# A change to a kernel

A Trainium2 kernel in raw Bass. Each change is traced through the code before it is run; then its result is given, and at the end why.

## The inputs

The reference program's inputs, by name, type and shape:

~~~text
x: float32 [6250, 256]
src: int32 [100000]
dst: int32 [100000]
edge_attr_20: float32 [100000, 20]
L0_gnn_Wf1: float32 [20, 256]
L0_gnn_bf1: float32 [256]
L0_gnn_Wf2: float32 [256, 256]
L0_gnn_bf2: float32 [256]
L0_gnn_Wu1: float32 [256, 256]
L0_gnn_bu1: float32 [256]
L0_gnn_Wu2: float32 [256, 256]
L0_gnn_bu2: float32 [256]
L0_gnn_gamma: float32 [256]
L0_gnn_beta: float32 [256]
L0_mix_Wqkv: float32 [256, 768]
L0_mix_Wproj: float32 [256, 256]
L0_mix_bproj: float32 [256]
L0_mix_ln_g: float32 [256]
L0_mix_ln_b: float32 [256]
L0_mix_Wg1: float32 [256, 64]
L0_mix_bg1: float32 [64]
L0_mix_Wg2: float32 [64, 256]
L0_mix_bg2: float32 [256]
L0_ffn_W_fx: float32 [256, 512]
L0_ffn_b_fx: float32 [512]
L0_ffn_W_x: float32 [256, 512]
L0_ffn_b_x: float32 [512]
L0_ffn_W_slice: float32 [64, 64]
L0_ffn_b_slice: float32 [64]
L0_ffn_W_q: float32 [64, 64]
L0_ffn_W_k: float32 [64, 64]
L0_ffn_W_v: float32 [64, 64]
L0_ffn_W_out: float32 [512, 256]
L0_ffn_b_out: float32 [256]
L0_ffn_temperature: float32 [1, 8, 1, 1]
~~~

## The kernel

This version passes the check below. Parts that the changes do not touch are left out, as marked.

~~~python
from contextlib import ExitStack
import concourse.bass as bass
from concourse import mybir
from concourse.alu_op_type import AluOpType as ALU
F32 = mybir.dt.float32
F32R = mybir.dt.float32r
I32 = mybir.dt.int32
ACT = mybir.ActivationFunctionType
X = mybir.AxisListType.X
ds = bass.ds
P = 128
NODES, C = 6250, 256
CB = C // P
NT = -(-NODES // P)
TAIL = NODES - (NT - 1) * P
NPAD = NT * P
GT = 7
NG = NT // GT
# ... lines 19 to 26 left out
PAD_SRC = NODES + P
ROWS = -(-(PAD_SRC + 1) // P) * P
TABLES = 2
MH, MD = 8, 32
GH = C // 4
FH, FD, FG = 8, 64, 64
HG = FH * FG
HGB = HG // P
EPS = 1e-5
BIAS_ROWS = 33
XW = C + 2
# ... lines 38 to 47 left out
        self.raw = sb(name + "_raw", [P, NT, 6], F32)
        self.mean = sb(name + "_mean", [P, NT], F32)
        self.rstd = sb(name + "_rstd", [P, NT], F32)
        self.tmp = sb(name + "_tmp", [P, 3, NT], F32)
def combine_moments(nc, dve, m, t0, n, step, base):
# ... lines 53 to 55 left out
    nc.vector.tensor_tensor(s, half(1), half(4), ALU.add).then_inc(step, 1)
    nc.vector.tensor_tensor(d, half(1), half(4), ALU.subtract).then_inc(step, 1)
    nc.vector.tensor_tensor(q, half(2), half(5), ALU.add).then_inc(step, 1)
    dve.wait_ge(step, base + 3)
    nc.vector.tensor_scalar(cut(m.mean), s, 0.5, None, ALU.mult).then_inc(step, 1)
    nc.vector.scalar_tensor_tensor(out=d, in0=d, scalar=0.25, in1=d, op0=ALU.mult,
                                   op1=ALU.mult).then_inc(step, 1)
    nc.vector.tensor_scalar(q, q, 1.0 / C, EPS, ALU.mult, ALU.add).then_inc(step, 1)
    dve.wait_ge(step, base + 6)
    nc.vector.tensor_tensor(cut(m.rstd), q, d, ALU.add).then_inc(step, 1)
MOMENT_STEPS = 7
def first_layernorm(nc, sem, sb, g):
    parts = [(12 * k, 12) for k in range(4)] + [(NT - 1, 1)]
    x = sb("x_rows_a", [P, NT, C], F32)
    xn = sb("xn_a", [P, NT, C], F32)
    ones_f = sb("ones_f", [BIAS_ROWS, P], F32)
    x_in = [sem(f"x_in{k}") for k in range(len(parts))]
    tail_clear = sem("a_tail_clear")
    stats = sem("a_stats")
    step = sem("a_step")
# ... lines 76 to 80 left out
    zero_ready = sem("a_zero_ready")
# ... lines 82 to 87 left out
    width = g.zeros.shape[1]
    m = g.mom
    last = len(parts) - 1
    with nc.Block() as block:
        @block.sync
        def _(sp):
            for k, (t0, n) in enumerate(parts[:-1]):
                sp.dma_start(x[:, t0:t0 + n, :], split_rows(g.x_dram, t0, n)).then_inc(x_in[k], 16)
            sp.wait_ge(tail_clear, 1)
            sp.dma_start(x[0:TAIL, NT - 1, :], g.x_dram[(NT - 1) * P:NODES, :]).then_inc(x_in[last], 16)
            for k, (t0, n) in enumerate(parts):
# ... lines 99 to 104 stand in the diff
            nc.gpsimd.memset(g.ident[:], 0.0).then_inc(filled, 1)
            nc.gpsimd.memset(g.earlier[:], 1.0).then_inc(filled, 1)
            pool.wait_ge(filled, 2)
            nc.gpsimd.affine_select(out=g.ident[:], in_=g.ident[:], compare_op=ALU.not_equal, fill=1.0,
                                    base=0, pattern=[[-1, P]], channel_multiplier=1)
            nc.gpsimd.affine_select(out=g.earlier[:], in_=g.earlier[:], compare_op=ALU.is_gt, fill=0.0,
                                    base=0, pattern=[[-1, P]], channel_multiplier=1)
            nc.gpsimd.iota(g.trash_i[:], pattern=[[0, 1]], base=TRASH, channel_multiplier=1)
        @block.scalar
        def _(act):
            with nc.allow_non_contiguous_dma(reason="bias columns: a few hundred elements"):
                for t, src in g.weights:
                    act.dma_start(t[:], src).then_inc(weights_in, 16)
            act.wait_ge(bias_clear, len(g.biases))
# ... lines 119 to 129 stand in the diff
                nc.scalar.activation(m.rstd[:, t0:t0 + n], m.rstd[:, t0:t0 + n], ACT.Sqrt).then_inc(std_ready, 1)
            act.wait_ge(weights_in, 16 * len(g.weights))
        @block.vector
        def _(dve):
            nc.vector.memset(x[:, NT - 1, :], 0.0).then_inc(tail_clear, 1)
            for whole, _, _ in g.biases:
                nc.vector.memset(whole[:], 0.0).then_inc(bias_clear, 1)
            nc.vector.memset(ones_f[:], 1.0).then_inc(ones_filled, 1)
            dve.wait_ge(ones_filled, 1)
            nc.vector.tensor_copy(g.ones2[:], ones_f[:])
            def gather_stats(k):
                t0, n = parts[k]
                dve.wait_ge(x_in[k], 16)
                for t in range(t0, t0 + n):
                    nc.vector.bn_stats(m.raw[:, t, :], x[:, t, :]).then_inc(stats, 1)
                dve.wait_ge(stats, t0 + n)
                combine_moments(nc, dve, m, t0, n, step, MOMENT_STEPS * k)
                dve.wait_ge(step, MOMENT_STEPS * (k + 1))
                dve.sem_inc(var_ready, 1)
            def normalise(k):
                t0, n = parts[k]
                dve.wait_ge(std_ready, k + 1)
                nc.vector.reciprocal(m.rstd[:, t0:t0 + n], m.rstd[:, t0:t0 + n]).then_inc(rstd_ready, 1)
                dve.wait_ge(rstd_ready, k + 1)
                for t in range(t0, t0 + n):
                    nc.vector.tensor_scalar(xn[:, t, :], x[:, t, :], m.mean[:, t:t + 1],
                                            m.rstd[:, t:t + 1], ALU.subtract, ALU.mult).then_inc(xn_ready, 1)
            for k in range(len(parts)):
                gather_stats(k)
                if k:
                    normalise(k - 1)
            normalise(last)
            dve.wait_ge(bias_in, 32 * len(g.biases))
            for k, (whole, halves, _) in enumerate(g.biases):
                low = slice(BIAS_ROWS - 1, BIAS_ROWS)
                nc.vector.tensor_copy(halves[:], whole[:]).then_inc(halved, 1)
                dve.wait_ge(halved, k + 1)
                nc.vector.tensor_tensor(halves[low, :], whole[low, :], halves[low, :].bitcast(F32), ALU.subtract)
# ... lines 168 to 171 left out
def as_row(a):
    return a.rearrange("(a n) -> a n", a=1)
# ... lines 174 to 202 left out
def bias_row(sb, g, name):
    whole = sb(name + "_row", [BIAS_ROWS, C], F32)
# ... lines 205 to 219 left out
def messages_and_attention(nc, sem, sb, g):
# ... lines 221 to 257 left out
    hid_ready = sem("e_hid_ready")
# ... lines 259 to 266 left out
    sum_ready = sem("e_sum_ready")
# ... lines 268 to 270 left out
    res = sb("res_stage", [P, GT, C], F32)
# ... lines 272 to 283 left out
    stats = sem("m_stats")
    step = sem("m_step")
# ... lines 286 to 289 left out
    folded = sem("m_folded")
# ... lines 291 to 298 left out
    def along(eng, chunk, scores=None, gram=None, context=None, output=None):
# ... lines 300 to 318 left out
    with nc.Block() as block:
        @block.sync
        def _(sp):
# ... lines 322 to 373 left out
        def _(pool):
# ... lines 375 to 411 left out
        def _(pe):
# ... lines 413 to 492 left out
            def gram(s, slot):
# ... lines 494 to 496 left out
                if 4 <= slot < 4 + GT:
# ... lines 498 to 500 left out
                    rows = rows_of(s * GT + t)
# ... lines 502 to 504 left out
                if 5 <= slot < 5 + GT:
# ... lines 506 to 509 left out
                    rows = rows_of(s * GT + t)
# ... lines 511 to 578 left out
        def _(act):
# ... lines 580 to 630 left out
            def output(s, slot):
# ... lines 632 to 637 left out
                if 5 <= slot < 7:
                    h = slot - 5
                    act.wait_ge(k_made, k0 + h + 1)
                    A.activation(hid[:, ds(h * HC, HC)], bankK[0:GH, 0:HC], ACT.Gelu,
                                 bias=g.bg1f[:, 0:1]).then_inc(k_free, 1)
                if 7 <= slot < 11:
# ... lines 644 to 646 left out
                    A.activation(gate[:, f, ds(h * HC, HC)], bankK[:, 0:HC], ACT.Sigmoid,
                                 bias=g.bg2[:, f:f + 1]).then_inc(k_free, 1)
# ... lines 649 to 653 left out
        def _(dve):
# ... lines 655 to 710 left out
            def scores(s, slot):
# ... lines 712 to 724 left out
                if slot == 9:
                    dve.wait_ge(k_free, 1 + 4 * NG)
                    for f in range(CB):
                        V.tensor_reduce(g.neg_k_max[:, f:f + 1], g.k_max[:, f, :], X, ALU.max,
                                        negate=True).then_inc(maxed, 1)
# ... lines 730 to 745 left out
            def gram(s, slot):
                if is_first(s) and slot == 0:
                    dve.wait_ge(std_ready, 1)
                if 4 <= slot < 4 + GT:
                    t = slot - 4
                    rows = rows_of(s * GT + t)
# ... lines 752 to 777 left out
            def output(s, slot):
                t0, k0 = T_OUT + T_OUT_PER * s, K_OUT + K_OUT_PER * s
                if slot < 4:
                    if slot == 0:
                        dve.wait_ge(stage_in, 16 * (2 * NG + s + 1))
# ... lines 783 to 788 left out
                if 4 <= slot < 8:
                    k = slot - 4
                    if k == 0:
                        dve.wait_ge(x_in, 16 * (s + 1) + (16 if isinstance(s, int) and s == NG - 1 else 0))
                    tiles = pair_tiles(k)
                    here = slice(tiles[0], tiles[-1] + 1)
                    V.tensor_tensor(res[:, here, :], res[:, here, :], xn[:, here, :], ALU.add).then_inc(presum_ready, 1)
                if 8 <= slot < 12:
# ... lines 797 to 801 left out
                    V.tensor_tensor(cols, bankT[:, 0:HC], cols, ALU.mult).then_inc(t_free, 1)
                if slot >= 12:
                    k = slot - 12
                    tiles = pair_tiles(k)
                    here = slice(tiles[0], tiles[-1] + 1)
                    dve.wait_ge(presum_ready, 4 * s + k + 1)
                    dve.wait_ge(k_made, k0 + 6 + k + 1)
                    V.tensor_tensor(res[:, here, :], bankK[:, 0:len(tiles) * C].rearrange("p (t c) -> p t c", c=C),
                                    res[:, here, :], ALU.add).then_inc(res_ready, 1)
                    dve.wait_ge(res_ready, 4 * s + k + 1)
                    dve.sem_inc(k_free, 1)
            dve.sem_inc(t_free, 1)
            dve.sem_inc(k_free, 1)
# ... lines 815 to 819 left out
            V.tensor_scalar(to_trash[:], src_f[:], trash_f[:, 0:1], -1.0, ALU.subtract, ALU.mult).then_inc(cols_ready, 1)
# ... lines 821 to 826 left out
            V.tensor_tensor(wf1_parts[32:64, :], wf1_raw[32:64, :], wf1_parts[32:64, :].bitcast(F32),
                            ALU.subtract).then_inc(wf1_ready, 1)
            split_attr(0, 0, 0)
            split_attr(0, 0, 1)
            for j in range(PAIRS):
                equal(0, 0, j)
# ... lines 833 to 838 stand in the diff
    res_in = sem("u_res_in")
    agg_ready = sem("u_agg_ready")
    turned = sem("u_turned")
    turn_copied = sem("u_turn_copied")
    hid_made = sem("u_hid_made")
    hid_ready = sem("u_hid_ready")
    h_made = sem("u_h_made")
    h_ready = sem("u_h_ready")
    stats = sem("u_stats")
    chain = sem("u_chain")
    norm_ready = sem("u_norm_ready")
    back_made = sem("u_back_made")
    back_ready = sem("u_back_ready")
    part = [[sb(f"part{p}{k}", [P, GT, C], F32) for k in range(TABLES)] for p in range(2)]
# ... lines 853 to 855 left out
    raw = sb("bn_raw", [P, CB, 2 * NG, 6], F32)
    mv = sb("bn_mv", [P, CB, 2], F32)
    sd = sb("bn_sd", [P, CB], F32)
    scale = sb("bn_scale", [P, CB], F32)
    shift = sb("bn_shift", [P, CB], F32)
    turn = [g.ps[0], g.ps[1]]
# ... lines 862 to 867 stand in the diff
            for s in range(NG):
                if s >= 2:
                    sp.wait_ge(turned, 4 * (s - 1))
# ... lines 871 to 876 stand in the diff
            for s in range(NG):
                pe.wait_ge(agg_ready, s + 1)
                for k in range(4):
                    if 4 * s + k >= 2:
                        pe.wait_ge(turn_copied, 4 * s + k - 1)
                    for t in range(2 * k, min(2 * k + 2, GT)):
                        for b in range(CB):
                            mm = nc.tensor.transpose(turn[k % 2][:, ds((t % 2 * CB + b) * P, P)],
                                                     part[s % 2][0][:, t, ds(b * P, P)], g.ident[:])
                    mm.then_inc(turned, 1)
                pe.wait_ge(turn_copied, 4 * s + 4)
                for w, src, bank, made, ready in ((g.wu1, aggT, ups, hid_made, hid_ready),
                                                  (g.wu2, hidT, hps, h_made, h_ready)):
                    if w is g.wu2:
                        pe.wait_ge(hid_ready, 4 * s + 4)
                    for j in range(4):
                        h, f = j // CB, j % CB
                        if 4 * s + j >= 2:
                            pe.wait_ge(ready, 4 * s + j - 1)
                        for b in range(CB):
# ... lines 897 to 902 stand in the diff
                    if 4 * s + k >= 2:
                        pe.wait_ge(back_ready, 4 * s + k - 1)
                    for t in range(2 * k, min(2 * k + 2, GT)):
                        for f in range(CB):
                            mm = nc.tensor.transpose(bps[k % 2][:, ds((t % 2 * CB + f) * P, P)],
                                                     hT[:, f, ds(s * GC + t * P, P)], g.ident[:])
                    mm.then_inc(back_made, 1)
        @block.scalar
        def _(act):
            with nc.allow_non_contiguous_dma(reason="bias columns: a few hundred elements"):
                for t, src in weights:
                    act.dma_start(t[:], src).then_inc(weights_in, 16)
            act.wait_ge(weights_in, 16 * len(weights))
            for s in range(NG):
                for k in range(4):
                    n = 2 if k < 3 else 1
                    act.wait_ge(turned, 4 * s + k + 1)
                    if s:
                        act.wait_ge(hid_made, 4 * s)
                    nc.scalar.activation(
                        aggT[:, :, ds(k * 2 * P, n * P)].rearrange("p f (t n) -> p f t n", n=P),
                        turn[k % 2][:, 0:n * C].rearrange("p (t f n) -> p f t n", f=CB, n=P),
                        ACT.Copy).then_inc(turn_copied, 1)
                for j in range(4):
                    h, f = j // CB, j % CB
                    act.wait_ge(hid_made, 4 * s + j + 1)
                    if s:
                        act.wait_ge(h_made, 4 * s)
                    nc.scalar.activation(hidT[:, f, ds(h * HC, HC)], ups[f][:, 0:HC], ACT.Silu,
                                         bias=g.bu1[:, f:f + 1]).then_inc(hid_ready, 1)
            act.wait_ge(chain, 3)
            nc.scalar.activation(sd[:], sd[:], ACT.Sqrt).then_inc(chain, 1)
            act.wait_ge(chain, 8)
            for s in range(NG):
                for f in range(CB):
# ... lines 938 to 950 stand in the diff
                    gather_sums(s + 1)
                for j in range(4):
                    h, f = j // CB, j % CB
                    dve.wait_ge(h_made, 4 * s + j + 1)
                    nc.vector.tensor_scalar(hT[:, f, ds(s * GC + h * HC, HC)], hps[f][:, 0:HC],
                                            g.bu2[:, f:f + 1], None, ALU.add).then_inc(h_ready, 1)
                    dve.wait_ge(h_ready, 4 * s + j + 1)
                    n = HC if s < NG - 1 else tail_cols(s, h)
                    nc.vector.bn_stats(raw[:, f, 2 * s + h, :],
                                       hT[:, f, ds(s * GC + h * HC, n)]).then_inc(stats, 1)
            dve.wait_ge(stats, 4 * NG)
            for f in range(CB):
# ... lines 963 to 968 stand in the diff
            nc.vector.tensor_tensor(scale[:], g.gamma[:], sd[:], ALU.mult).then_inc(chain, 1)
            dve.wait_ge(chain, 6)
            nc.vector.tensor_tensor(shift[:], mv[:, :, 0], scale[:], ALU.mult).then_inc(chain, 1)
            dve.wait_ge(chain, 7)
            nc.vector.tensor_tensor(shift[:], g.beta[:], shift[:], ALU.subtract).then_inc(chain, 1)
            dve.wait_ge(res_in, 16)
            for s in range(NG):
                for k in range(4):
                    n = 2 if k < 3 else 1
                    dve.wait_ge(back_made, 4 * s + k + 1)
# ... lines 979 to 1050 stand in the diff
    logit_made = sem("h_logit_made")
    max_ready = sem("h_max_ready")
    shifted = sem("h_shifted")
    exp_ready = sem("h_exp_ready")
    sum_ready = sem("h_sum_ready")
    inv_ready = sem("h_inv_ready")
    w_ready = sem("h_w_ready")
# ... lines 1058 to 1170 stand in the diff
    b_fx = sb("b_fx", [1, FH * FD], F32)
    w_q = sb("w_q", [FD, FD], F32)
    w_k = sb("w_k", [FD, FD], F32)
    w_v = sb("w_v", [FD, FD], F32)
    w_out = sb("w_out", [FD, FH, C], F32)
    norm = sb("norm", [P, HGB, 2], F32)
    tok = sb("tok", [P, HGB, XW], F32)
    tokT = sb("tokT", [P, CB, HG], F32)
    share = sb("share", [1, HG], F32)
    fxT = sb("fxT", [FD, HG], F32)
    qT = sb("qT", [FD, HG], F32)
    kT = sb("kT", [FD, HG], F32)
    v = sb("v", [FG, FH * FD], F32)
    at = sb("at", [FG, HG], F32)
    atT = sb("atT", [FG, HG], F32)
    neg = sb("neg", [FG, FH], F32)
    tot = sb("a_tot", [FG, FH], F32)
    oT = sb("oT", [FD, HG], F32)
    loaded = sem("i_loaded")
    vec = sem("i_vec")
    mat = sem("i_mat")
    expo = sem("i_exp")
    acc = g.ps[4:8]
    heads = lambda ap: ap.rearrange("p (h n) -> p h n", h=FH)
    wide = lambda ap: ap.unsqueeze(2).to_broadcast([FG, FH, FG])
    with nc.Block() as block:
        @block.sync
        def _(sp):
            for t, src in ((w_fx, w["ffn_W_fx"].rearrange("(b p) n -> p b n", p=P)),
                           (b_fx, w["ffn_b_fx"].rearrange("(a n) -> a n", a=1)),
                           (w_q, w["ffn_W_q"]), (w_k, w["ffn_W_k"]), (w_v, w["ffn_W_v"]),
                           (w_out, w["ffn_W_out"].rearrange("(h d) n -> d h n", h=FH))):
                sp.dma_start(t[:], src).then_inc(loaded, 16)
        @block.vector
        def _(dve):
            V = nc.vector
            for q in range(HGB):
                V.tensor_scalar(norm[:, q, 0:1], acc[q][:, C:C + 1], EPS, None, ALU.add).then_inc(vec, 1)
            dve.wait_ge(vec, 4)
            V.reciprocal(norm[:, :, 1], norm[:, :, 0]).then_inc(vec, 1)
            dve.wait_ge(vec, 5)
            for q in range(HGB):
                V.tensor_scalar(tok[:, q, :], acc[q][:, 0:XW], norm[:, q, 1:2], None, ALU.mult).then_inc(vec, 1)
            dve.wait_ge(mat, 1)
            for b in range(CB):
                V.tensor_copy(tokT[:, b, :], g.ps[b][:]).then_inc(vec, 1)
            V.tensor_copy(share[:], g.ps[2][0:1, :]).then_inc(vec, 1)
            dve.wait_ge(mat, 2)
            V.tensor_copy(fxT[:], g.ps[3][0:FD, :]).then_inc(vec, 1)
            dve.wait_ge(mat, 3)
            V.tensor_copy(qT[:], g.ps[4][0:FD, :]).then_inc(vec, 1)
            V.tensor_copy(kT[:], g.ps[5][0:FD, :]).then_inc(vec, 1)
# ... lines 1223 to 1241 left out
        def _(act):
            act.wait_ge(vec, 18)
            nc.scalar.activation(at[:], at[:], ACT.Exp, scale=float(FD) ** -0.5).then_inc(expo, 1)
        @block.tensor
        def _(pe):
# ... lines 1247 to 1286 left out
def slice_output(nc, sem, sb, g):
    made = sem("j_made")
# ... lines 1289 to 1292 left out
    with nc.Block() as block:
        @block.tensor
        def _(pe):
            for u in range(NT):
                if u % 2 == 0 and u >= 8:
                    pe.wait_ge(ready, u // 2 - 3)
                out = yps[u // 2 % 4][:, ds(u % 2 * C, C)]
                nc.tensor.matmul(out, g.ones2[:], g.b_out[:], start=True, stop=False)
                for q in range(HGB):
                    mm = nc.tensor.matmul(out, g.wT[:, q, ds(u * P, P)], g.m_out[:, q, :], start=False, stop=q == HGB - 1)
                if u % 2 or u == NT - 1:
                    mm.then_inc(made, 1)
        @block.vector
        def _(dve):
            for k in range(-(-NT // 2)):
                n = min(2, NT - 2 * k)
                dve.wait_ge(made, k + 1)
                here = g.res[:, ds(2 * k, n), :]
                nc.vector.tensor_tensor(here, yps[k % 4][:, 0:n * C].rearrange("p (t c) -> p t c", c=C), here,
                                        ALU.add).then_inc(ready, 1)
        @block.sync
        def _(sp):
            done = 0
            whole = NT - 1
            for t0 in range(0, whole, 8):
                sp.wait_ge(ready, t0 // 2 + 4)
                sp.dma_start(split_rows(g.out_dram, t0, 8), g.res[:, t0:t0 + 8, :]).then_inc(stored[0], 16)
                done += 16
            sp.wait_ge(ready, -(-NT // 2))
            sp.dma_start(g.out_dram[whole * P:NODES, :], g.res[0:TAIL, whole, :]).then_inc(stored[1], 16)
            sp.wait_ge(stored[0], done)
            sp.wait_ge(stored[1], 16)
def gps_layer(nc, w, x, attr_T, src_rows, src_cols, dst_cols, out):
    with ExitStack() as ctx:
        def sem(name):
            return ctx.enter_context(nc.semaphore(name))
        def sb(name, shape, dt):
            return ctx.enter_context(nc.sbuf_tensor(name, shape, dt))
        def scoped(stage, *args):
            with ExitStack() as inner:
                stage(nc, sem, lambda *a: inner.enter_context(nc.sbuf_tensor(*a)), *args)
# ... lines 1334 to 1338 left out
        g.sums_dram = [nc.dram_tensor(f"sums{k}", [ROWS, C], F32).ap() for k in range(TABLES)]
        g.ps = [ctx.enter_context(nc.psum_tensor(f"bank{b}", [P, 512], F32)) for b in range(8)]
        g.ident = sb("ident", [P, P], F32)
        g.earlier = sb("earlier", [P, P], F32)
        g.trash_i = sb("trash_i", [P, 1], I32)
        g.mom = Moments(sb, "mom")
        g.ones2 = sb("ones2", [BIAS_ROWS, P], F32R)
        g.biases = []
        g.bf2, g.bproj, g.b_out = (bias_row(sb, g, name) for name in ("gnn_bf2", "mix_bproj", "ffn_b_out"))
        with ExitStack() as mixing:
            sb_mix = lambda *a: mixing.enter_context(nc.sbuf_tensor(*a))
            g.weights = mixing_weights(sb_mix, g)
            g.zeros = sb_mix("zeros", [P, 1600], F32)
            g.tables_clear = sem("tables_clear")
            g.clear_count = 16 * TABLES * (ROWS // P * C // g.zeros.shape[1])
            scoped(first_layernorm, g)
            g.xT = sb_mix("xT", [P, CB, NPAD], F32)
            g.k_max = sb_mix("k_max", [P, CB, 2 * NG], F32)
            g.neg_k_max = sb_mix("neg_k_max", [P, CB], F32)
            g.k_sum = sb_mix("k_sum", [P, CB, 2 * NG], F32)
            g.k_tot = sb_mix("k_tot", [P, CB], F32)
            g.k_inv = sb_mix("k_inv", [P, CB], F32)
            g.bg1f = sb_mix("bg1f", [GH, 1], F32)
            g.wg1f = sb_mix("wg1f", [P, CB, GH], F32)
            g.head_mask = sb_mix("head_mask", [P, P], F32)
# ... lines 1364 to 1377 stand in the diff
def kernel(**inputs):
    import numpy as np
    from concourse import bacc
    from concourse.bass_utils import run_bass_kernel_spmd
    a = {k: np.asarray(v) for k, v in inputs.items()}
    attr_T = np.zeros((EF, EPAD), np.float32)
# ... lines 1384 to 1386 left out
    dst = np.zeros((EPAD,), np.int32)
# ... lines 1388 to 1395 left out
    weights["ffn_W_xT"] = np.ascontiguousarray(weights.pop("ffn_W_x").reshape(C, FH, FD).transpose(2, 1, 0))
# ... lines 1397 to 1405 left out
~~~

## The check

Each version is built for the chip and then run in the instruction-level simulator with its race detector on. The run must end, and the outputs must be finite and agree with the reference within bounds. A version can fail by a data race, a semaphore race, a deadlock, NaN or inf, wrong values, a read of memory that it has not written, or a refusal by the build. The simulator fills memory that was never written with NaN and refuses most reads of bytes that still belong to an earlier tile.

## Change 1, to the kernel above

~~~diff
--- before.py
+++ after.py
@@ -99,6 +99,11 @@
                 sp.wait_ge(xn_ready, t0 + n)
                 sp.dma_start(split_rows(g.xn_dram, t0, n), xn[:, t0:t0 + n, :]).then_inc(xn_out, 16)
             sp.wait_ge(xn_out, 16 * len(parts))
+            sp.wait_ge(zero_ready, 1)
+            for table in g.sums_dram:
+                flat = table.rearrange("(p r) c -> p (r c)", p=P)
+                for k in range(ROWS // P * C // width):
+                    sp.dma_start(flat[:, k * width:(k + 1) * width], g.zeros[:]).then_inc(g.tables_clear, 16)
         @block.gpsimd
         def _(pool):
             nc.gpsimd.memset(g.zeros[:], 0.0).then_inc(zero_ready, 1)
@@ -119,11 +124,6 @@
             for whole, _, row in g.biases:
                 for k in (0, BIAS_ROWS - 1):
                     act.dma_start(whole[k:k + 1, :], row).then_inc(bias_in, 16)
-            act.wait_ge(zero_ready, 1)
-            for table in g.sums_dram:
-                flat = table.rearrange("(p r) c -> p (r c)", p=P)
-                for k in range(ROWS // P * C // width):
-                    act.dma_start(flat[:, k * width:(k + 1) * width], g.zeros[:]).then_inc(g.tables_clear, 16)
             for k in range(len(parts)):
                 t0, n = parts[k]
                 act.wait_ge(var_ready, k + 1)
@@ -833,6 +833,23 @@
             out_rows(0, 0)
             along(dve, chunk, scores, gram, context, output)
 def update_nodes(nc, sem, sb, g):
+    w = g.w
+    wx_t = sb("wx_t", [FD, FH, C], F32)
+    w_slice = sb("w_slice", [FD, FG], F32)
+    b_x = sb("b_x", [FD, FH], F32)
+    b_slice = sb("b_slice", [1, FG], F32)
+    temp = sb("temp", [P, FH], F32)
+    inv_temp = sb("inv_temp", [P, FH], F32)
+    bias = sb("slice_bias", [1, HG], F32)
+    spread = sb("slice_bias_rows", [BIAS_ROWS, HG], F32)
+    ends = sb("slice_bias_ends", [1, BIAS_ROWS], F32)
+    fold = sem("u_fold")
+    folded = sem("u_folded")
+    row_stats = sem("u_row_stats")
+    step = sem("u_step")
+    root = sem("u_root")
+    slice_in = sem("u_slice_in")
+    m = g.mom
     parts_in = [sem(f"u_parts_in{p}") for p in range(2)]
     weights = update_weights(sb, g)
     weights_in = sem("u_weights_in")
@@ -862,6 +879,9 @@
     ups = [g.ps[2], g.ps[3]]
     hps = [g.ps[4], g.ps[5]]
     bps = [g.ps[6], g.ps[7]]
+    FOLD_BIAS = 7
+    heads = lambda ap: ap.rearrange("p (h n) -> p h n", h=FH)
+    wide = lambda ap, n: ap.unsqueeze(2).to_broadcast([n, FH, FG])
     with nc.Block() as block:
         @block.sync
         def _(sp):
@@ -871,6 +891,13 @@
                 for k in range(TABLES):
                     sp.dma_start(part[s % 2][k][:], split_rows(g.sums_dram[k], s * GT, GT)).then_inc(parts_in[s % 2], 16)
             sp.dma_start(g.res[:], split_rows(g.res_dram, 0, NT)).then_inc(res_in, 16)
+            sp.dma_start(wx_t[:], w["ffn_W_xT"]).then_inc(slice_in, 16)
+            sp.dma_start(w_slice[:], w["ffn_W_slice"]).then_inc(slice_in, 16)
+            with nc.allow_non_contiguous_dma(reason="512 elements of bias"):
+                sp.dma_start(b_x[:], w["ffn_b_x"].rearrange("(h d) -> d h", h=FH)).then_inc(slice_in, 16)
+            sp.dma_start(b_slice[:], as_row(w["ffn_b_slice"])).then_inc(slice_in, 16)
+            sp.dma_start(temp[:], w["ffn_temperature"].rearrange("a h b c -> (a b c) h").to_broadcast([P, FH]))\
+              .then_inc(slice_in, 16)
         @block.tensor
         def _(pe):
             pe.wait_ge(weights_in, 16 * len(weights))
@@ -897,6 +924,18 @@
                             mm = nc.tensor.matmul(bank[f][:, 0:HC], w[:, b, ds(f * P, P)], src[:, b, ds(h * HC, HC)],
                                                   start=b == 0, stop=b == CB - 1)
                         mm.then_inc(made, 1)
+            pe.wait_ge(slice_in, 80)
+            pe.wait_ge(turn_copied, 4 * NG)
+            pe.wait_ge(hid_ready, 4 * NG)
+            for b in range(CB):
+                for h in range(FH):
+                    nc.tensor.matmul(g.ps[b][:, ds(h * FG, FG)], wx_t[:, h, ds(b * P, P)], w_slice[:],
+                                     start=True, stop=True)
+            for h in range(FH):
+                mm = nc.tensor.matmul(g.ps[2][0:1, ds(h * FG, FG)], b_x[:, h:h + 1], w_slice[:], start=True, stop=True)
+            mm.then_inc(folded, 1)
+            pe.wait_ge(fold, FOLD_BIAS)
+            nc.tensor.matmul(g.ps[3][0:BIAS_ROWS, :], ends[:], bias[:], start=True, stop=True).then_inc(folded, 1)
             for s in range(NG):
                 pe.wait_ge(norm_ready, CB * (s + 1))
                 for k in range(4):
@@ -938,13 +977,41 @@
                     cols = hT[:, f, ds(s * GC, GC)]
                     nc.scalar.activation(cols, cols, ACT.Identity, bias=shift[:, f:f + 1],
                                          scale=scale[:, f:f + 1]).then_inc(norm_ready, 1)
+            act.wait_ge(step, MOMENT_STEPS)
+            nc.scalar.activation(m.rstd[:], m.rstd[:], ACT.Sqrt).then_inc(root, 1)
         @block.vector
         def _(dve):
+            def fold_slices():
+                dve.wait_ge(fold, 5)
+                dve.wait_ge(folded, 1)
+                nc.vector.tensor_tensor(heads(bias[:]), heads(g.ps[2][0:1, :]),
+                                        b_slice[:].unsqueeze(1).to_broadcast([1, FH, FG]), ALU.add).then_inc(fold, 1)
+                dve.wait_ge(fold, 6)
+                nc.vector.tensor_tensor(heads(bias[:]), heads(bias[:]), wide(inv_temp[0:1, :], 1),
+                                        ALU.mult).then_inc(fold, 1)
+                for b in range(CB):
+                    nc.vector.tensor_tensor(heads(g.w_logit[:, b, :]), heads(g.ps[b][:]), wide(inv_temp[:], P), ALU.mult)
+                dve.wait_ge(folded, 2)
+                nc.vector.tensor_copy(spread[:], g.ps[3][0:BIAS_ROWS, :]).then_inc(fold, 1)
+                dve.wait_ge(fold, 8)
+                nc.vector.tensor_copy(g.logit_bias[:], spread[:]).then_inc(fold, 1)
+                dve.wait_ge(fold, 9)
+                low = slice(BIAS_ROWS - 1, BIAS_ROWS)
+                nc.vector.tensor_tensor(g.logit_bias[low, :], spread[low, :], g.logit_bias[low, :].bitcast(F32),
+                                        ALU.subtract)
             def gather_sums(s):
                 dve.wait_ge(parts_in[s % 2], 32 * (s // 2 + 1))
                 a, b = part[s % 2]
                 nc.vector.tensor_tensor(a[:], a[:], b[:], ALU.add).then_inc(agg_ready, 1)
             dve.wait_ge(weights_in, 16 * len(weights))
+            nc.vector.memset(ends[:], 0.0).then_inc(fold, 1)
+            dve.wait_ge(fold, 1)
+            for k in (0, BIAS_ROWS - 1):
+                nc.vector.memset(ends[:, k:k + 1], 1.0).then_inc(fold, 1)
+            dve.wait_ge(slice_in, 80)
+            nc.vector.tensor_scalar(temp[:], temp[:], 0.1, 5.0, ALU.max, ALU.min).then_inc(fold, 1)
+            dve.wait_ge(fold, 4)
+            nc.vector.reciprocal(inv_temp[:], temp[:]).then_inc(fold, 1)
             gather_sums(0)
             for s in range(NG):
                 if s + 1 < NG:
@@ -963,6 +1030,7 @@
                 nc.vector.bn_aggr(mv[:, f, :], raw[:, f, :, :]).then_inc(chain, 1)
             dve.wait_ge(chain, 2)
             nc.vector.tensor_scalar(sd[:], mv[:, :, 1], EPS, None, ALU.add).then_inc(chain, 1)
+            fold_slices()
             dve.wait_ge(chain, 4)
             nc.vector.reciprocal(sd[:], sd[:]).then_inc(chain, 1)
             dve.wait_ge(chain, 5)
@@ -979,72 +1047,15 @@
                     here = g.res[:, ds(s * GT + 2 * k, n), :]
                     nc.vector.tensor_tensor(here, bps[k % 2][:, 0:n * C].rearrange("p (t c) -> p t c", c=C),
                                             here, ALU.add).then_inc(back_ready, 1)
-def slice_weights(nc, sem, sb, g):
-    w = g.w
-    wx_t = sb("wx_t", [FD, FH, C], F32)
-    w_slice = sb("w_slice", [FD, FG], F32)
-    b_x = sb("b_x", [FD, FH], F32)
-    b_slice = sb("b_slice", [1, FG], F32)
-    temp = sb("temp", [P, FH], F32)
-    inv_temp = sb("inv_temp", [P, FH], F32)
-    bias = sb("slice_bias", [1, HG], F32)
-    loaded = sem("f_loaded")
-    chain = sem("f_chain")
-    made = sem("f_made")
-    stats = sem("f_stats")
-    step = sem("f_step")
-    m = g.mom
-    with nc.Block() as block:
-        @block.sync
-        def _(sp):
-            sp.dma_start(wx_t[:], w["ffn_W_xT"]).then_inc(loaded, 16)
-            sp.dma_start(w_slice[:], w["ffn_W_slice"]).then_inc(loaded, 16)
-            with nc.allow_non_contiguous_dma(reason="512 elements of bias"):
-                sp.dma_start(b_x[:], w["ffn_b_x"].rearrange("(h d) -> d h", h=FH)).then_inc(loaded, 16)
-            sp.dma_start(b_slice[:], w["ffn_b_slice"].rearrange("(a n) -> a n", a=1)).then_inc(loaded, 16)
-            sp.dma_start(temp[:], w["ffn_temperature"].rearrange("a h b c -> (a b c) h").to_broadcast([P, FH]))\
-              .then_inc(loaded, 16)
-        @block.tensor
-        def _(pe):
-            pe.wait_ge(loaded, 80)
-            for b in range(CB):
-                for h in range(FH):
-                    nc.tensor.matmul(g.ps[b][:, ds(h * FG, FG)], wx_t[:, h, ds(b * P, P)], w_slice[:],
-                                     start=True, stop=True)
-            for h in range(FH):
-                mm = nc.tensor.matmul(g.ps[2][0:1, ds(h * FG, FG)], b_x[:, h:h + 1], w_slice[:], start=True, stop=True)
-            mm.then_inc(made, 1)
-        @block.scalar
-        def _(act):
-            act.wait_ge(step, MOMENT_STEPS)
-            nc.scalar.activation(m.rstd[:], m.rstd[:], ACT.Sqrt).then_inc(step, 1)
-        @block.vector
-        def _(dve):
-            heads = lambda ap: ap.rearrange("p (h n) -> p h n", h=FH)
-            wide = lambda ap, n: ap.unsqueeze(2).to_broadcast([n, FH, FG])
-            dve.wait_ge(loaded, 80)
-            nc.vector.tensor_scalar(temp[:], temp[:], 0.1, 5.0, ALU.max, ALU.min).then_inc(chain, 1)
-            dve.wait_ge(chain, 1)
-            nc.vector.reciprocal(inv_temp[:], temp[:]).then_inc(chain, 1)
-            dve.wait_ge(chain, 2)
-            dve.wait_ge(made, 1)
-            for b in range(CB):
-                nc.vector.tensor_tensor(heads(g.w_logit[:, b, :]), heads(g.ps[b][:]), wide(inv_temp[:], P), ALU.mult)
-            nc.vector.tensor_tensor(heads(bias[:]), heads(g.ps[2][0:1, :]),
-                                    b_slice[:].unsqueeze(1).to_broadcast([1, FH, FG]), ALU.add).then_inc(chain, 1)
-            dve.wait_ge(chain, 3)
-            nc.vector.tensor_tensor(heads(bias[:]), heads(bias[:]), wide(inv_temp[0:1, :], 1), ALU.mult).then_inc(chain, 1)
-            dve.wait_ge(chain, 4)
-            nc.vector.tensor_copy(g.bias_parts[:, 0, :], bias[:]).then_inc(chain, 1)
-            dve.wait_ge(chain, 5)
-            nc.vector.tensor_tensor(g.bias_parts[:, 1, :], bias[:], g.bias_parts[:, 0, :].bitcast(F32), ALU.subtract)
-            with dve.Fori(0, NT) as t:
-                nc.vector.bn_stats(m.raw[:, t, :], g.res[:, t, :]).then_inc(stats, 1)
-            dve.wait_ge(stats, NT)
+                    dve.wait_ge(back_ready, 4 * s + k + 1)
+                    for t in range(s * GT + 2 * k, s * GT + 2 * k + n):
+                        nc.vector.bn_stats(m.raw[:, t, :], g.res[:, t, :]).then_inc(row_stats, 1)
+            dve.wait_ge(row_stats, NT)
             combine_moments(nc, dve, m, 0, NT, step, 0)
-            dve.wait_ge(step, MOMENT_STEPS + 1)
+            dve.wait_ge(root, 1)
             nc.vector.reciprocal(m.rstd[:], m.rstd[:])
 def slice_tokens(nc, sem, sb, g):
+    RING = 4
     x2_ready = sem("h_x2_ready")
     turned = sem("h_turned")
     x2T_ready = sem("h_x2T_ready")
@@ -1058,113 +1069,132 @@
     w_turned = sem("h_w_turned")
     wT_ready = sem("h_wT_ready")
     tok_made = sem("h_tok_made")
-    ones_ready = sem("h_ones_ready")
-    x2 = [sb(f"x2_{p}", [P, XW], F32) for p in range(2)]
+    x2 = [sb(f"x2_{p}", [P, XW], F32) for p in range(RING)]
     x2T = [sb(f"x2T_{p}", [P, CB, P], F32) for p in range(2)]
-    ex = [sb(f"ex_{p}", [P, HG], F32) for p in range(2)]
+    ex = [sb(f"ex_{p}", [P, HG], F32) for p in range(RING)]
     neg_max = [sb(f"neg_max{p}", [P, FH], F32) for p in range(2)]
     tot = [sb(f"tot{p}", [P, FH], F32) for p in range(2)]
     m = g.mom
     tps = g.ps[0]
-    lps = g.ps[1]
-    wps = [g.ps[2], g.ps[3]]
+    lps = [g.ps[1], g.ps[2]]
+    wps = g.ps[3]
     acc = g.ps[4:8]
     heads = lambda ap: ap.rearrange("p (h n) -> p h n", h=FH)
     wide = lambda ap: ap.unsqueeze(2).to_broadcast([P, FH, FG])
+    def is_known(t, bound):
+        return isinstance(t, int) and t < bound
     def over_tiles(eng, step):
-        step(0, 0)
-        step(1, 1)
-        with eng.Fori(1, NT // 2) as i:
-            step(2 * i, 0)
-            step(2 * i + 1, 1)
-        step(NT - 1, 0)
+        for t in range(RING):
+            step(t, t)
+        whole = (NT - 2) // RING
+        with eng.Fori(1, whole) as i:
+            for r in range(RING):
+                step(RING * i + r, r)
+        for t in range(RING * whole, NT):
+            step(t, t % RING)
     with nc.Block() as block:
         @block.tensor
         def _(pe):
-            def turn_x(t, p):
+            def turn_x(t, r):
                 pe.wait_ge(x2_ready, t + 1)
+                if not is_known(t, 1):
+                    pe.wait_ge(x2T_ready, t)
+                for b in range(CB):
+                    mm = nc.tensor.transpose(tps[:, ds(b * P, P)], x2[r][:, ds(b * P, P)], g.ident[:])
+                mm.then_inc(turned, 1)
+            def logits(t, r):
+                bank = lps[r % 2][:]
                 pe.wait_ge(x2T_ready, t + 1)
+                if not is_known(t, 2):
+                    pe.wait_ge(shifted, t - 1)
+                nc.tensor.matmul(bank, g.ones2[:], g.logit_bias[:], start=True, stop=False)
                 for b in range(CB):
-                    mm = nc.tensor.transpose(tps[:, ds(b * P, P)], x2[p][:, ds(b * P, P)], g.ident[:])
-                mm.then_inc(turned, 1)
-            def logits(t, p):
-                pe.wait_ge(x2T_ready, t + 2)
-                pe.wait_ge(shifted, t + 1)
-                nc.tensor.matmul(lps[:], g.ones2[0:1, :], g.bias_parts[:, 0, :], start=True, stop=False)
-                nc.tensor.matmul(lps[:], g.ones2[0:1, :], g.bias_parts[:, 1, :], start=False, stop=False)
-                for b in range(CB):
-                    mm = nc.tensor.matmul(lps[:], x2T[p][:, b, :], g.w_logit[:, b, :], start=False, stop=b == CB - 1)
+                    mm = nc.tensor.matmul(bank, x2T[r % 2][:, b, :], g.w_logit[:, b, :], start=False, stop=b == CB - 1)
                 mm.then_inc(logit_made, 1)
-            def use(t, p):
+            def use(t, r):
                 pe.wait_ge(w_ready, t + 1)
-                pe.wait_ge(wT_ready, t + 1)
+                if not is_known(t, 1):
+                    pe.wait_ge(wT_ready, t)
                 for q in range(HGB):
-                    mm = nc.tensor.transpose(wps[p][:, ds(q * P, P)], ex[p][:, ds(q * P, P)], g.ident[:])
+                    mm = nc.tensor.transpose(wps[:, ds(q * P, P)], ex[r][:, ds(q * P, P)], g.ident[:])
                 mm.then_inc(w_turned, 1)
                 rows = rows_of(t)
                 for q in range(HGB):
-                    mm = nc.tensor.matmul(acc[q][:, 0:XW], ex[p][0:rows, ds(q * P, P)], x2[p][0:rows, :],
-                                          start=isinstance(t, int) and t == 0, stop=isinstance(t, int) and t == NT - 1)
+                    mm = nc.tensor.matmul(acc[q][:, 0:XW], ex[r][0:rows, ds(q * P, P)], x2[r][0:rows, :],
+                                          start=is_known(t, 1), stop=isinstance(t, int) and t == NT - 1)
                 mm.then_inc(tok_made, 1)
-            def step(t, p):
-                turn_x(t, p)
-                logits(t, p)
-                if not (isinstance(t, int) and t == 0):
-                    use(t - 1, 1 - p)
+            def step(t, r):
+                if not (isinstance(t, int) and t == NT - 1):
+                    turn_x(t + 1, (r + 1) % RING)
+                logits(t, r)
+                if not is_known(t, 2):
+                    use(t - 2, (r - 2) % RING)
+            turn_x(0, 0)
             over_tiles(pe, step)
-            use(NT - 1, 0)
+            for t in (NT - 2, NT - 1):
+                use(t, t % RING)
         @block.scalar
         def _(act):
-            act.sem_inc(x2T_ready, 1)
-            act.sem_inc(wT_ready, 2)
-            def copy_x(t, p):
+            def copy_x(t, r):
                 act.wait_ge(turned, t + 1)
-                if not (isinstance(t, int) and t < 2):
+                if not is_known(t, 2):
                     act.wait_ge(logit_made, t - 1)
-                nc.scalar.activation(x2T[p][:], tps[:, 0:C].rearrange("p (b n) -> p b n", b=CB),
+                nc.scalar.activation(x2T[r % 2][:], tps[:, 0:C].rearrange("p (b n) -> p b n", b=CB),
                                      ACT.Copy).then_inc(x2T_ready, 1)
-            def expo(t, p):
-                act.wait_ge(shifted, t + 2)
-                nc.scalar.activation(ex[p][:], ex[p][:], ACT.Exp).then_inc(exp_ready, 1)
-            def copy_w(t, p):
+            def expo(t, r):
+                act.wait_ge(shifted, t + 1)
+                nc.scalar.activation(ex[r][:], ex[r][:], ACT.Exp).then_inc(exp_ready, 1)
+            def copy_w(t):
                 act.wait_ge(w_turned, t + 1)
-                nc.scalar.activation(g.wT[:, :, ds(t * P, P)], wps[p][:].rearrange("p (q n) -> p q n", q=HGB),
+                nc.scalar.activation(g.wT[:, :, ds(t * P, P)], wps[:].rearrange("p (q n) -> p q n", q=HGB),
                                      ACT.Copy).then_inc(wT_ready, 1)
-            def step(t, p):
-                copy_x(t, p)
-                if not (isinstance(t, int) and t == 0):
-                    copy_w(t - 1, 1 - p)
-                expo(t, p)
+            def step(t, r):
+                if not (isinstance(t, int) and t == NT - 1):
+                    copy_x(t + 1, (r + 1) % RING)
+                if not is_known(t, 2):
+                    copy_w(t - 2)
+                expo(t, r)
+            copy_x(0, 0)
             over_tiles(act, step)
-            copy_w(NT - 1, 0)
+            for t in (NT - 2, NT - 1):
+                copy_w(t)
         @block.vector
         def _(dve):
-            for p in range(2):
-                nc.vector.memset(x2[p][:, C:C + 1], 1.0)
-                nc.vector.memset(x2[p][:, C + 1:XW], 0.0)
-            dve.sem_inc(shifted, 1)
-            def normalise(t, p):
-                if not (isinstance(t, int) and t < 2):
-                    dve.wait_ge(tok_made, t - 1)
-                nc.vector.tensor_scalar(x2[p][:, 0:C], g.res[:, t, :], m.mean[:, ds(t, 1)], m.rstd[:, ds(t, 1)],
-                                        ALU.subtract, ALU.mult).then_inc(x2_ready, 1)
-            def softmax(t, p):
+            V = nc.vector
+            def normalise(t, r):
+                if not is_known(t, RING):
+                    dve.wait_ge(tok_made, t - RING + 1)
+                V.tensor_scalar(x2[r][:, 0:C], g.res[:, t, :],
+                                m.mean[:, ds(t, 1)], m.rstd[:, ds(t, 1)],
+                                ALU.subtract, ALU.mult).then_inc(x2_ready, 1)
+            def shift(t, r):
                 dve.wait_ge(logit_made, t + 1)
-                nc.vector.tensor_reduce(neg_max[p][:], heads(lps[:]), X, ALU.max, negate=True).then_inc(max_ready, 1)
+                V.tensor_reduce(neg_max[r % 2][:], heads(lps[r % 2][:]), X, ALU.max, negate=True).then_inc(max_ready, 1)
                 dve.wait_ge(max_ready, t + 1)
-                nc.vector.tensor_tensor(heads(ex[p][:]), heads(lps[:]), wide(neg_max[p][:]), ALU.add).then_inc(shifted, 1)
+                if not is_known(t, RING):
+                    dve.wait_ge(tok_made, t - RING + 1)
+                V.tensor_tensor(heads(ex[r][:]), heads(lps[r % 2][:]), wide(neg_max[r % 2][:]),
+                                ALU.add).then_inc(shifted, 1)
+            def divide(t, r):
                 dve.wait_ge(exp_ready, t + 1)
-                nc.vector.tensor_reduce(tot[p][:], heads(ex[p][:]), X, ALU.add).then_inc(sum_ready, 1)
+                V.tensor_reduce(tot[r % 2][:], heads(ex[r][:]), X, ALU.add).then_inc(sum_ready, 1)
                 dve.wait_ge(sum_ready, t + 1)
-                nc.vector.reciprocal(tot[p][:], tot[p][:]).then_inc(inv_ready, 1)
+                V.reciprocal(tot[r % 2][:], tot[r % 2][:]).then_inc(inv_ready, 1)
                 dve.wait_ge(inv_ready, t + 1)
-                nc.vector.tensor_tensor(heads(ex[p][:]), heads(ex[p][:]), wide(tot[p][:]), ALU.mult).then_inc(w_ready, 1)
-            def step(t, p):
-                if not (isinstance(t, int) and t == NT - 1):
-                    normalise(t + 1, 1 - p)
-                softmax(t, p)
+                V.tensor_tensor(heads(ex[r][:]), heads(ex[r][:]), wide(tot[r % 2][:]), ALU.mult).then_inc(w_ready, 1)
+            def step(t, r):
+                shift(t, r)
+                if not is_known(t, 1):
+                    divide(t - 1, (r - 1) % RING)
+                if not (isinstance(t, int) and t >= NT - 2):
+                    normalise(t + 2, (r + 2) % RING)
+            for r in range(RING):
+                V.memset(x2[r][:, C:C + 1], 1.0)
+                V.memset(x2[r][:, C + 1:XW], 0.0)
             normalise(0, 0)
+            normalise(1, 1)
             over_tiles(dve, step)
+            divide(NT - 1, (NT - 1) % RING)
 def slice_attention(nc, sem, sb, g):
     w = g.w
     w_fx = sb("w_fx", [P, CB, FH * FD], F32)
@@ -1364,14 +1394,13 @@
             g.wqm = sb_mix("wqm", [P, CB, C], F32)
             scoped(messages_and_attention, g)
         g.res = sb("res", [P, NT, C], F32)
+        g.w_logit = sb("w_logit", [P, CB, HG], F32)
+        g.logit_bias = sb("logit_bias", [BIAS_ROWS, HG], F32R)
         scoped(update_nodes, g)
         with ExitStack() as late:
             sb_late = lambda *a: late.enter_context(nc.sbuf_tensor(*a))
-            g.w_logit = sb_late("w_logit", [P, CB, HG], F32)
-            g.bias_parts = sb_late("bias_parts", [1, 2, HG], F32R)
             g.m_out = sb_late("m_out", [P, HGB, C], F32)
             g.wT = sb_late("wT", [P, HGB, NPAD], F32)
-            scoped(slice_weights, g)
             scoped(slice_tokens, g)
             scoped(slice_attention, g)
             scoped(slice_output, g)
~~~

### Trace

1. Hunks in order.
 - first_layernorm, sp: waits `zero_ready` and issues the `g.sums_dram` clears on `g.tables_clear`; act loses the same lines.
 - update_nodes allocations: `wx_t`, `w_slice`, `b_x`, `b_slice`, `temp`, `inv_temp`, `bias`, `spread`, `ends`; semaphores `fold`, `folded`, `row_stats`, `step`, `root`, `slice_in`.
 - update_nodes, sp: five more loads on `slice_in`, placed after the `g.res` load.
 - pe: fold matmuls into banks 0, 1, 2, and 3, between the layer loop and the back transposes.
 - act: a Sqrt on `m.rstd`, incrementing `root`.
 - dve: `fold_slices`; a preamble on `ends`, `temp` and `inv_temp` ahead of `gather_sums(0)`; a call after the third `chain` step; per-row `bn_stats` in the last loop.
 - slice_weights removed.
 - slice_tokens: RING = 4 for `x2` and `ex`, two logit banks (1, 2), `wps` in bank 3, reordered steps.
 - gps_layer: `w_logit` and `logit_bias` allocated before update_nodes; `bias_parts` removed.

2. Table clear. The fill of `g.zeros` is `nc.gpsimd.memset(g.zeros[:], 0.0).then_inc(zero_ready, 1)`, and sp waits for 1 before the first clear. sp first waits `xn_out` at 16 * 5 = 80, which depends on dve and act, and neither waits on `tables_clear` in the printed lines of this block. The number of DMAs and the total `g.clear_count` are unchanged. `g.zeros` lives in the mixing stack, so it outlives the block. Closed.

3. Space. In update_nodes: `res` 49*256*4 = 50176 bytes, four `part` buffers 4*7168 = 28672, `wx_t` 8192, `w_logit` 4096, and `logit_bias`, `bias`, `spread` 2048 each. `hT`'s shape is in lines left out; at two blocks of 6272 columns it would take about 50176. In slice_tokens: `res` 50176, `wT` 4*6272*4 = 100352, `ex` 8192, `x2` 4128, `x2T` 2048, `w_logit` 4096, `m_out` 4096 and `logit_bias` 2048 come to about 175 KB before small persistent tiles. That stays well below the roughly 208 KiB that the Trainium skill's SBUF page gives. No refusal is visible.

4. Legality of the fold operands. `wx_t[:, h, ds(b * P, P)]` is 64 x 128 and `w_slice` 64 x 64, so the output is 128 x 64 in `g.ps[b]`. `b_x[:, h:h + 1]` gives 1 x 64. `ends` is 1 x 33 and `bias` 1 x 512, giving 33 x 512 fp32, one bank. The low row of `spread` and `logit_bias` starts at partition 32 on both sides. Rows 1 to 31 are zero because those columns of `ends` are zero; row 0 carries the rounded bias and row 32 the remainder. The operands are sound.

5. PSUM reuse by the fold. Can act still be reading banks 0 to 3? The pe waits are `pe.wait_ge(turn_copied, 4 * NG)` and `pe.wait_ge(hid_ready, 4 * NG)`, 28 each, covering the last reads of `turn` and `ups`. dve reads banks 0, 1 and 2 after `folded` 1, while pe writes bank 3 after `fold` 7. The banks differ, so these accesses do not meet.

6. Counting `fold`: the `ends` memset gives 1, two column memsets give 3, the temperature clamp 4, the reciprocal 5, the bias add 6 and multiply 7, the spread copy 8, the rounded copy 9. The waits 1, 4, 5, 6, 7, 8, 9 match that order, and only dve increments. Consistent.

7. Where does each wait stand in its engine's stream? NT = ceil(6250 / 128) = 49, GT = 7, NG = 7. The dve stream starts: `dve.wait_ge(weights_in, 16 * len(weights))`, three memsets, `dve.wait_ge(slice_in, 80)`, the clamp, the reciprocal, and only then `gather_sums(0)`. What raises `slice_in` to 80? Five loads, all on sp, 16 each.

8. The sp stream by hand. s = 0: two loads into `part[0]`. s = 1: two loads into `part[1]`. s = 2: `if s >= 2: sp.wait_ge(turned, 4 * (s - 1))`, a wait for 4. The middle trip s = 4 would wait for 12, and s = 6 for 20. After the loop come the `g.res` load and then the five `slice_in` loads. While sp stands at s = 2, none of the five has been issued, so `slice_in` is 0.

9. Who raises `turned` to 4? Only pe, through `mm.then_inc(turned, 1)`, four times for s = 0. Before those transposes stands `pe.wait_ge(agg_ready, s + 1)`, a wait for 1. `agg_ready` is incremented only by the addition inside `gather_sums`. Its first call stands behind `dve.wait_ge(slice_in, 80)`.

10. Does another path break the ring? act issues the `weights` loads and then waits `turned` 1; it issues none of the slice loads. pe's own `slice_in` wait stands after its loop, so it is not the cause. No printed increment seeds `agg_ready` or `turned`. The ring is sp (turned 4), pe (agg_ready 1), dve (slice_in 80), sp. It is independent of timing, since sp cannot reach its post-loop loads with `turned` at 0.

11. Remaining update_nodes places. Row statistics: `dve.wait_ge(back_ready, 4 * s + k + 1)` precedes each `bn_stats` on the rows just added, and the total is 49 increments of `row_stats`. `step` reaches 7, act's Sqrt raises `root` to 1, and dve waits for it before the reciprocal. These hold.

12. slice_tokens. `whole` = 47 // 4 = 11, so the steps are t = 0..3, 4..43 in the loop, and 44..48. At t = 2, pe turns tile 3, makes logits 2 after `shifted` 1, then uses tile 0 after `w_ready` 1. dve has by then done `divide(0)` in step 1, and `normalise(4)` in step 2 waits for `tok_made` 1, which that use supplies. At t = 20, `shift` waits for `tok_made` 17, so tile 16, the previous owner of `ex[0]`, is finished. At t = 48 there is no further turn; `use(47)` and `use(48)` follow, with `divide(48)` last on dve. No second fault appears.

13. Weighing. The fold arithmetic, banks and ring buffers hold up. The wait in steps 7 to 10 is a closed cycle on every schedule, met early in update_nodes, before any output is stored. No race, bad read or build rule was found ahead of it. The forecast is a run that never ends, with sp, pe and dve waiting on each other.

Verdict before the run: it deadlocks (chance of passing: 3 in 100).

### Result

The version deadlocked.

~~~text
DeadlockException: Deadlock detected!
simulate(): machine quiescent with 60 timeline(s) still parked — deadlock:
  core 0 I-13567: parked on SemWait { wait: SyncWait { sync_type: semaphore, id: 180, ant_name: Some("u_turned"), wait_mode: sem_ge_imm, wait_value: Some(4), wait_reg: None }, receive_overhead_ns: 0 }
  core 0 I-13591: parked on SemWait { wait: SyncWait { sync_type: semaphore, id: 179, ant_name: Some("u_agg_ready"), wait_mode: sem_ge_imm, wait_value: Some(1), wait_reg: None }, receive_overhead_ns: 29 }
~~~

## Trying a fix

Step 10 names the ring. `u_turned` at 4 is the wait of sp at s = 2, and `u_agg_ready` at 1 is the first wait of pe. Moving the five `slice_in` loads ahead of the loop of sp lets dve reach `gather_sums(0)`.

~~~diff
--- before.py
+++ after.py
@@ -886,10 +886,4 @@
         @block.sync
         def _(sp):
-            for s in range(NG):
-                if s >= 2:
-                    sp.wait_ge(turned, 4 * (s - 1))
-                for k in range(TABLES):
-                    sp.dma_start(part[s % 2][k][:], split_rows(g.sums_dram[k], s * GT, GT)).then_inc(parts_in[s % 2], 16)
-            sp.dma_start(g.res[:], split_rows(g.res_dram, 0, NT)).then_inc(res_in, 16)
             sp.dma_start(wx_t[:], w["ffn_W_xT"]).then_inc(slice_in, 16)
             sp.dma_start(w_slice[:], w["ffn_W_slice"]).then_inc(slice_in, 16)
@@ -899,4 +893,10 @@
             sp.dma_start(temp[:], w["ffn_temperature"].rearrange("a h b c -> (a b c) h").to_broadcast([P, FH]))\
               .then_inc(slice_in, 16)
+            for s in range(NG):
+                if s >= 2:
+                    sp.wait_ge(turned, 4 * (s - 1))
+                for k in range(TABLES):
+                    sp.dma_start(part[s % 2][k][:], split_rows(g.sums_dram[k], s * GT, GT)).then_inc(parts_in[s % 2], 16)
+            sp.dma_start(g.res[:], split_rows(g.res_dram, 0, NT)).then_inc(res_in, 16)
         @block.tensor
         def _(pe):
~~~

With the five loads first, `slice_in` reaches 80 without any wait of sp, so dve passes its preamble and pe gets `agg_ready` 1. The count stays 5 * 16, both `slice_in` waits ask for the full total, and no tile is added. The loads write only their own tiles. The main risk is a second fault in the fold or in the new ring of `slice_tokens`, neither of which has run yet; their recounted waits hold. Chance of passing: 85 in 100.

The patched version passed the check.

The run confirms that the ring is gone and that the fold and the new `slice_tokens` pass in the simulator; the patched version was not run on a chip. The patch cures the fault and adds no wait; it gives up only issuing the table and `g.res` loads first. By the printed waits, the dve preamble could instead stand before `fold_slices()`; that version was not run. The cause's "the first wait of pe" is false: `pe.wait_ge(weights_in, 16 * len(weights))` precedes it.

## Why change 1 failed

The deciding rule comes from the code: each engine meets its waits in program order. The Trainium skill's DMA page adds that a semaphore wait is held on the issuing sequencer before dispatch. In the starting kernel these loads opened the sync stream of `slice_weights`, a separate block, with no wait before them.

On a chip the same waits could not be met, and the skill's page on hangs names an unsatisfiable set of waits as a cause of hangs; not run.

The trace in hindsight. Steps 7 to 10 decided it, and they hold. The message confirms the sp and pe waits; the dve wait is read from the code. In step 3 the size of `hT` rests on left-out lines, stated as a condition. The failing run stopped before `slice_tokens`, so it tested nothing in step 12. The patched version keeps that code, the fold and the moved table clear unchanged, and its pass settles those doubts for the simulator only.

To carry over. When loads from a separate block are merged behind a loop of the engine that issues them, compare the first wait on their semaphore with every wait the issuing engine must pass before it issues them. Here a consumer's preamble wait stood ahead of the work that would have released that loop.
